# A change to a kernel

A Trainium2 kernel in raw Bass. Each change is traced through the code before it is run; then its result is given, and at the end why.

## The inputs

The reference program's inputs, by name, type and shape:

~~~text
dense_ctx: float32 [1024, 16]
ids: int32 [1024, 32]
tbl_0: float32 [125000, 32]
tbl_1: float32 [125000, 32]
tbl_2: float32 [125000, 32]
tbl_3: float32 [1250, 32]
tbl_4: float32 [1000, 32]
tbl_5: float32 [1000, 32]
tbl_6: float32 [1250, 32]
tbl_7: float32 [12500, 32]
tbl_8: float32 [1250, 32]
tbl_9: float32 [125000, 32]
tbl_10: float32 [1000, 32]
tbl_11: float32 [125000, 32]
tbl_12: float32 [1000, 32]
tbl_13: float32 [12500, 32]
tbl_14: float32 [1250, 32]
tbl_15: float32 [12500, 32]
tbl_16: float32 [12500, 32]
tbl_17: float32 [1250, 32]
tbl_18: float32 [1250, 32]
tbl_19: float32 [125000, 32]
tbl_20: float32 [125000, 32]
tbl_21: float32 [12500, 32]
tbl_22: float32 [12500, 32]
tbl_23: float32 [1250, 32]
tbl_24: float32 [1000, 32]
tbl_25: float32 [1000, 32]
tbl_26: float32 [12500, 32]
tbl_27: float32 [1250, 32]
tbl_28: float32 [1250, 32]
tbl_29: float32 [1000, 32]
tbl_30: float32 [1000, 32]
tbl_31: float32 [1250, 32]
W_top1: float32 [272, 512]
b_top1: float32 [512]
W_top2: float32 [512, 256]
b_top2: float32 [256]
W_top3: float32 [256, 1]
L0_rec_filter_0: float32 [1, 1024, 128]
L0_rec_filter_1: float32 [1, 4096, 128]
~~~

## The kernel

This version passes the check below. Parts that the changes do not touch are left out, as marked.

~~~python
from contextlib import ExitStack
import concourse.bass as bass
from concourse import mybir
F32 = mybir.dt.float32
F32R = mybir.dt.float32r
BF16 = mybir.dt.bfloat16
I32 = mybir.dt.int32
U32 = mybir.dt.uint32
ALU = mybir.AluOpType
ACT = mybir.ActivationFunctionType
AX = mybir.AxisListType
P = 128
FIELDS = 32
DIM = 32
BATCH = 1024
N1 = 128
N2 = 128
COLS = 512
B_TILE = COLS // DIM
TILES = BATCH // B_TILE
BLOCKS = BATCH // P
T_BLOCK = TILES // BLOCKS
PARTS = 3
XROWS = PARTS * FIELDS
H_CHUNK = 8
M_CHUNK = P // H_CHUNK
FORMS = FIELDS // H_CHUNK
TURNS = N1 // M_CHUNK
MG = TURNS // 2
GROUPS = 2 * FORMS
GCOLS = MG * COLS
S_CHUNK = P // FIELDS
SHIFTS = FIELDS // 2 // S_CHUNK
HALF = FIELDS // 2
KINDS = "PFPPPPFV"
LEAD = {"P": 5, "V": 5, "F": 1}
FULL = [g for g in range(GROUPS) if KINDS[g] == "F"]
SPLIT = [g for g in range(GROUPS) if KINDS[g] != "F"]
ON_POOL = [g for g in range(GROUPS) if KINDS[g] == "P"]
ON_DVE = [g for g in range(GROUPS) if KINDS[g] == "V"]
Z_RING = 3
HI_RING = 4
LO_RING = 3
POOL_CUTS = 1
MAKES = [sorted(((s + LEAD[KINDS[g]]) // GROUPS, g) for g in range(GROUPS)
                if (s + LEAD[KINDS[g]]) % GROUPS == g) for s in range(GROUPS)]
L1_AT = (3, 7)
ORDER = [made for step in MAKES for made in step]
AHEAD_OF = {g: ahead for ahead, g in ORDER}
FIRST = [g for ahead, g in ORDER if ahead]
LAST = [g for ahead, g in ORDER if not ahead]
MADE = FIRST + LAST
PAIRS = [MADE[2 * f:2 * f + 2] for f in range(FORMS)]
FORM_OF = [MADE.index(g) // 2 for g in range(GROUPS)]
HALF_OF = [MADE.index(g) % 2 for g in range(GROUPS)]
FORMS_AT = {0: (0, 2), 1: (0, 3), 2: (1, 0), 6: (1, 1)}
SELECTORS = FORMS + 1 + SHIFTS + 1
# ... lines 58 to 61 left out
CTX = 16
def ring_slot(parity, g, size):
    return (len(SPLIT) * parity + SPLIT.index(g)) % size
def slot_before(parity, g, size):
    at = len(SPLIT) * parity + SPLIT.index(g)
    back = next(n for n in range(1, 2 * len(SPLIT) + 1) if (at - n) % (2 * len(SPLIT)) % size == at % size)
    r = SPLIT.index(g) - back
    return -(r // len(SPLIT)), SPLIT[r % len(SPLIT)]
LAST_IN = sorted((max(g for g in SPLIT if ring_slot((TILES - 1) % 2, g, Z_RING) == n), n) for n in range(Z_RING))
T1_SLOT, T2_SLOT, H_SLOT = (n for _, n in LAST_IN)
def build_dlrm(nc, ctx_t, ids, tables, w_top1, b_top1, w_top2, b_top2, w_top3, filt0, filt0_t, filt1, selectors, out):
    es = ExitStack()
    with es:
        def sb(name, shape, dt):
            return es.enter_context(nc.sbuf_tensor(name, shape, dt))
        def sem(name):
            return es.enter_context(nc.semaphore(name))
        idx_now = sb("idx_now", [P, FIELDS], I32)
        emb = sb("emb", [P, FIELDS, DIM], F32)
        emb_t = sb("emb_t", [P, DIM, 32], F32)
        parts = sb("parts", [P, PARTS, 2, DIM, B_TILE], BF16)
        xs = sb("xs", [XROWS, 2 * T_BLOCK * COLS], BF16)
        sel = sb("sel", [XROWS, SELECTORS, P], BF16)
        rep = sb("rep", [P, COLS], F32)
        z1 = sb("z1", [P, MG, COLS], F32)
        z1_half = sb("z1_half", [3 * 32, COLS], F32)
        half_hl = sb("half_hl", [3 * 32, COLS], F32R)
        w0_lhh = sb("w0_lhh", [3 * 32, N1], F32R)
        w0 = sb("w0", [P, SHIFTS + 1, N1], F32)
        w1_hi = sb("w1_hi", [P, len(SPLIT), MG, N2], F32R)
        w1_lo = sb("w1_lo", [P, len(SPLIT), MG, N2], F32R)
        w1_full = sb("w1_full", [P, len(FULL), MG, N2], F32)
        prev = sb("prev", [P, 2, TURNS, COLS], F32)
        z = sb("z", [P, Z_RING + 1, GCOLS], F32)
        z_hi = sb("z_hi", [P, HI_RING, GCOLS], F32R)
        z_lo = sb("z_lo", [P, LO_RING, GCOLS], F32R)
        cur2 = sb("cur2", [P, DIM, B_TILE], F32)
        sums = sb("sums", [P, 2, BATCH], F32)
        ids_sb = sums[:, 1, BATCH - BLOCKS * FIELDS:BATCH].bitcast(I32).rearrange("p (k f) -> p k f", k=BLOCKS)
        w1_in_ring = z[:].rearrange("p r c -> p (r c)")[:, 0:len(SPLIT) * MG * N2]
        bias1 = sb("bias1", [P, TOP1 // P], F32)
        bias2 = sb("bias2", [P, TOP2 // P], F32)
        w3 = sb("w3", [P, TOP2 // P], F32)
        w0_t = z[:, Z_RING, 0:(SHIFTS + 1) * N1].rearrange("p (s n) -> p s n", n=N1)
        t1_w = z[:, T1_SLOT, 0:2 * TOP1].rearrange("p (k n) -> p k n", k=2)
        t1_wc = z[0:CTX, T1_SLOT, 2 * TOP1:3 * TOP1]
        t2_w = z[:, T2_SLOT, 0:4 * TOP2].rearrange("p (k n) -> p k n", k=4)
        ctx_sb = z[0:CTX, T2_SLOT, 4 * TOP2:4 * TOP2 + BATCH]
        hidden = [z[:, H_SLOT, :], z[:, Z_RING, :]]
        emb_tiles = emb_t[:].rearrange("p d (s b) -> p s d b", s=2)
        y = emb_t[0:1, :, :].rearrange("p d b -> p (d b)")
        ps = es.enter_context(nc.psum_tensor("ps", [P, 8, COLS], F32))
        X_BANK, S_BANK, ACC1, ACC2 = 0, 2, 4, 6
        ids_in = sem("ids_in")
        w0_in = sem("w0_in")
# ... lines 117 to 122 left out
        emb_taken = sem("emb_taken")
        part_ready = sem("part_ready")
        rest_ready = sem("rest_ready")
        parts_ready = sem("parts_ready")
        xs_first = sem("xs_first")
        xs_ready = sem("xs_ready")
        sel_ready = sem("sel_ready")
        w0_ready = sem("w0_ready")
        w1_hi_ready = sem("w1_hi_ready")
        w1_lo_ready = sem("w1_lo_ready")
        s_ready = sem("s_ready")
        rep_ready = sem("rep_ready")
        z1_ready = sem("z1_ready")
        half_hi = sem("half_hi")
        half_lo = sem("half_lo")
        w0_hi = sem("w0_hi")
        w0_lo = sem("w0_lo")
        l1_done = sem("l1_done")
        relu1_done = sem("relu1_done")
        sum1_done = sem("sum1_done")
# ... lines 143 to 150 left out
        cur2_free = sem("cur2_free")
# ... lines 152 to 154 left out
        TURN_DMAS = (2 * (MG - 1), 2 * (TURNS - MG))
        XS_DMAS = 4 * PARTS
        def spread_to(k):
            return 16 * XS_DMAS * k + 16 * (XS_DMAS - PARTS)
        def groups_to(t, g):
            return GROUPS * t + (g + 1)
        def made_to(t, g):
            if isinstance(t, int) and t == 0 and AHEAD_OF[g]:
                return FIRST.index(g) + 1
            if isinstance(t, int) and t == TILES - 1 and not AHEAD_OF[g]:
                return len(FIRST) + GROUPS * t + LAST.index(g) + 1
            return GROUPS * (t - AHEAD_OF[g]) + (len(FIRST) + ORDER.index((AHEAD_OF[g], g)) + 1)
        def rank(kind, t, g):
            return len(kind) * t + (kind.index(g) + 1)
        def z_slot(parity, g):
            return Z_RING if g in FULL else ring_slot(parity, g, Z_RING)
        def form_to(t, f):
            return FORMS * t + (f + 1)
        def reused(t, g, size):
            return not (isinstance(t, int) and slot_before(t % 2, g, size)[0] > t)
        def makes(t, parity, s):
            return [(t + ahead, g, parity ^ ahead) for ahead, g in MAKES[s]
                    if not (ahead and isinstance(t, int) and t == TILES - 1)]
        def at_start(t):
            return isinstance(t, int) and t == 0
        def every_tile(eng, tile):
            tile(0, 0, True)
            with eng.Fori(0, (TILES - 4) // 2) as i:
                tile(2 * i + 1, 1, True)
                tile(2 * i + 2, 0, True)
            tile(TILES - 3, 1, True)
            tile(TILES - 2, 0, False)
            tile(TILES - 1, 1, False)
        def every_tile_by_block(eng, tile):
            tile(0, 0, True)
            with eng.Fori(0, BLOCKS - 1) as k:
                tile(T_BLOCK * k + 1, 1, True)
                for part in range(PARTS):
                    tile(T_BLOCK * k + 2 + part, part % 2, True, k + 1, part)
                with eng.Fori(0, 2) as i:
                    tile(T_BLOCK * k + 2 * i + 5, 1, True)
                    tile(T_BLOCK * k + 2 * i + 6, 0, True)
            with eng.Fori(0, 2) as i:
                tile(TILES - T_BLOCK + 2 * i + 1, 1, True)
                tile(TILES - T_BLOCK + 2 * i + 2, 0, True)
            tile(TILES - 3, 1, True)
            tile(TILES - 2, 0, False)
            tile(TILES - 1, 1, False)
        block = es.enter_context(nc.Block())
        @block.sync
        def _(sp):
            sp.dma_start(ids_sb, ids.rearrange("(k p) f -> p k f", p=P)).then_inc(ids_in, 16)
            sp.dma_start(z[0:XROWS, 2, 0:SELECTORS * P], selectors).then_inc(sel_in, 16)
            sp.dma_start(w0[:], filt0).then_inc(w0_in, 16)
            sp.dma_start(w0_t, filt0_t).then_inc(w0_in, 16)
            sp.dma_start(w1_in_ring, filt1[:, 0:len(SPLIT) * MG * N2]).then_inc(w1_in, 16)
            for n in range(len(FULL)):
                sp.dma_start(w1_full[:, n, :, :].rearrange("p m n -> p (m n)"),
                             filt1[:, (len(SPLIT) + n) * MG * N2:(len(SPLIT) + n + 1) * MG * N2]).then_inc(small_in, 16)
            with nc.allow_non_contiguous_dma(reason="a few hundred bias and weight elements"):
                sp.dma_start(bias1[:], b_top1.rearrange("(c p) -> p c", p=P)).then_inc(small_in, 16)
                sp.dma_start(bias2[:], b_top2.rearrange("(c p) -> p c", p=P)).then_inc(small_in, 16)
                sp.dma_start(w3[:], w_top3.rearrange("(c p) o -> p (c o)", p=P)).then_inc(small_in, 16)
            def value(x):
                return x if isinstance(x, int) else sp.snap(x)
            def spread_parts(k):
                ready = value(k + 1)
                places = [value((k % 2) * (T_BLOCK * COLS) + q * 2 * COLS) for q in range(4)]
                sp.wait_ge(parts_ready, ready)
                for q, at in enumerate(places):
                    for part in range(PARTS):
                        sp.dma_start(xs[part * FIELDS:(part + 1) * FIELDS, bass.ds(at, 2 * COLS)],
                                     parts[q * 32:(q + 1) * 32, part, :, :, :].rearrange("p s d b -> p (s d b)")
                                     ).then_inc(xs_first if isinstance(k, int) and q == 0 else xs_ready, 16)
            def turn_prev(t, parity):
                ready = value(t + 1)
                sp.wait_ge(relu1_done, ready)
                for turn in range(1, TURNS):
                    cut = P - turn * M_CHUNK
                    done = turned[parity][turn // MG]
                    sp.dma_start(prev[0:cut, parity, turn, :],
                                 prev[turn * M_CHUNK:P, parity, 0, :]).then_inc(done, 16)
                    sp.dma_start(prev[cut:P, parity, turn, :],
                                 prev[0:turn * M_CHUNK, parity, 0, :]).then_inc(done, 16)
            spread_parts(0)
            turn_prev(0, 0)
            turn_prev(1, 1)
            def tile(t, parity, more, block=None, part=None):
                if not at_start(t) and not (isinstance(t, int) and t == TILES - 1):
                    turn_prev(t + 1, 1 - parity)
                if part == PARTS - 1:
                    spread_parts(block)
            every_tile_by_block(sp, tile)
            for g, _ in LAST_IN[:2]:
                if g in ON_POOL:
                    sp.wait_ge(lo_pool, rank(ON_POOL, TILES - 1, g))
                else:
                    sp.wait_ge(lo_dve, rank(ON_DVE, TILES - 1, g))
            sp.dma_start(t1_w, w_top1[0:2 * P, :].rearrange("(k p) n -> p k n", p=P)).then_inc(tower_in, 16)
            sp.dma_start(t1_wc, w_top1[2 * P:2 * P + CTX, :]).then_inc(tower_in, 16)
            sp.dma_start(ctx_sb, ctx_t).then_inc(tower_in, 16)
            sp.dma_start(t2_w, w_top2.rearrange("(k p) n -> p k n", p=P)).then_inc(tower_in, 16)
            sp.wait_ge(t_act, 14)
            sp.dma_start(out.rearrange("b o -> o b"), y).then_inc(y_out, 16)
            sp.wait_ge(y_out, 16)
        @block.gpsimd
        def _(pool):
            def gather(k, fields, idx):
                for f in fields:
                    nc.gpsimd.indirect_dma_start(
                        emb[:, f, :], None, tables[f],
                        bass.IndirectOffsetOnAxis(idx[:, f:f + 1].bitcast(U32), 0)).then_inc(gathered, 16)
            pool.wait_ge(ids_in, 16)
            gather(0, range(FIELDS), ids_sb[:, 0, :])
# ... lines 269 to 272 left out
            def low_part(t, g, parity):
                if g not in ON_POOL:
                    return
                pool.wait_ge(hi_ready, rank(SPLIT, t, g))
                back, used = slot_before(parity, g, LO_RING)
                if reused(t, g, LO_RING):
                    pool.wait_ge(mm_done, groups_to(t - back, used))
                for n in range(POOL_CUTS):
                    c = slice(n * GCOLS // POOL_CUTS, (n + 1) * GCOLS // POOL_CUTS)
                    last = nc.gpsimd.tensor_tensor(z_lo[:, ring_slot(parity, g, LO_RING), c],
                                                   z[:, z_slot(parity, g), c],
                                                   z_hi[:, ring_slot(parity, g, HI_RING), c].bitcast(F32),
                                                   ALU.subtract)
                last.then_inc(lo_pool, 1)
            for g in FIRST:
                low_part(0, g, 0)
            def tile(t, parity, k=None, fields=()):
                left = list(fields)
                for s in range(GROUPS):
                    for made in makes(t, parity, s):
                        low_part(*made)
                        if left and made[1] in ON_POOL:
                            gather(k, [left.pop(0)], idx_now)
                if left:
                    gather(k, left, idx_now)
            shares = [5, 5, 5, 5, 5, 4, 3, 0]
            by_tile = [range(sum(shares[:n]), sum(shares[:n + 1])) for n in range(T_BLOCK)]
            def half_before(k):
                for n in range(2):
                    tile(T_BLOCK * k + n + 1, (n + 1) % 2, k + 1, by_tile[6 + n])
            def half_after(k, more):
                if more:
                    pool.wait_ge(gathered, 16 * FIELDS * (k + 2))
                    nc.gpsimd.tensor_copy(idx_now[:], ids_sb[:, bass.ds(k + 2, 1), :].rearrange(
                        "p o f -> p (o f)")).then_inc(idx_ready, 1)
                    pool.wait_ge(idx_ready, k + 2)
                    pool.wait_ge(emb_taken, k + 2)
                for n in range(6):
                    tile(T_BLOCK * k + n + 3, (n + 1) % 2, k + 2, by_tile[n] if more else ())
# ... lines 312 to 322 left out
        def _(act):
            act.wait_ge(sel_in, 16)
            nc.scalar.activation(sel[:].rearrange("p k n -> p (k n)"), z[0:XROWS, 2, 0:SELECTORS * P],
                                 ACT.Copy).then_inc(sel_ready, 1)
            act.wait_ge(w0_ready, 1)
            nc.scalar.activation(w0_lhh[:], w0[0:96, SHIFTS, :], ACT.Copy).then_inc(w0_hi, 1)
            act.wait_ge(w1_in, 16)
            nc.scalar.activation(w1_hi[:].rearrange("p g m n -> p (g m n)"), w1_in_ring,
                                 ACT.Copy).then_inc(w1_hi_ready, 1)
            act.wait_ge(w1_hi_ready, 1)
            act.sem_inc(acc2_free, 2)
            def take_rep(t, first=False):
                act.wait_ge(s_ready, 4 * t + 1)
                if not first:
                    act.wait_ge(z1_ready, 3 * t)
                nc.scalar.activation(rep[:], ps[:, S_BANK, :], ACT.Copy).then_inc(rep_ready, 1)
            def relu1(t, parity, first=False):
                act.wait_ge(l1_done, t + 1)
                if not first:
                    act.wait_ge(z_ready, made_to(t - 2, LAST[-1]))
                    for half in range(2):
                        act.wait_ge(turned[parity][half], 16 * TURN_DMAS[half] * (t // 2))
                    act.wait_ge(sum1_done, t - 1)
                nc.scalar.activation(prev[:, parity, 0, :], ps[:, ACC1 + parity, :], ACT.Relu).then_inc(relu1_done, 1)
            def relu2(t, parity):
                act.wait_ge(mm_done, GROUPS * (t + 1))
                act.wait_ge(cur2_free, t + 1)
                nc.scalar.activation(cur2[:].rearrange("p d b -> p (d b)"), ps[:, ACC2 + parity, :],
                                     ACT.Relu).then_inc(acc2_free, 1)
            def high_part(t, g, parity):
                if g not in SPLIT:
                    return
                act.wait_ge(z_ready, made_to(t, g))
                back, used = slot_before(parity, g, HI_RING)
                if reused(t, g, HI_RING):
                    act.wait_ge(mm_done, groups_to(t - back, used))
                nc.scalar.activation(z_hi[:, ring_slot(parity, g, HI_RING), :], z[:, z_slot(parity, g), :],
                                     ACT.Copy).then_inc(hi_ready, 1)
            def high_half(t, first=False):
                act.wait_ge(z1_ready, 3 * t + 3)
                if not first:
                    act.wait_ge(l1_done, t)
                nc.scalar.activation(half_hl[:], z1_half[:], ACT.Copy).then_inc(half_hi, 1)
            def cast_part(k, part):
                if part == 0:
                    act.wait_ge(emb_taken, k + 1)
                    if not isinstance(k, int):
                        act.wait_ge(xs_ready, spread_to(k - 1))
                else:
                    act.wait_ge(rest_ready, 2 * k + part)
                nc.scalar.activation(parts[:, part, :, :, :], emb_tiles, ACT.Copy).then_inc(
                    parts_ready if part == PARTS - 1 else part_ready, 1)
            for part in range(PARTS):
                cast_part(0, part)
            for t in range(2):
                take_rep(t, t == 0)
                if t == 1:
                    high_part(0, FIRST[0], 0)
                high_half(t, t == 0)
                relu1(t, t, True)
            for g in FIRST[1:]:
                high_part(0, g, 0)
            def tile(t, parity, more, block=None, part=None):
                for s in range(GROUPS):
                    if block is not None and s == 3:
                        cast_part(block, part)
                    if s == 0 and not at_start(t) and not (isinstance(t, int) and t == TILES - 1):
                        relu1(t + 1, 1 - parity)
                    if more and s == 0:
                        take_rep(t + 2)
                    if s == 1 and not at_start(t):
                        relu2(t - 1, 1 - parity)
                    for made in makes(t, parity, s):
                        high_part(*made)
                    if more and s == 4:
                        high_half(t + 2)
            every_tile_by_block(act, tile)
            relu2(TILES - 1, 1)
            act.wait_ge(small_in, 16 * (3 + len(FULL)))
            act.wait_ge(mm_done, GROUPS * TILES)
            for half in range(2):
                for o in range(4):
                    act.wait_ge(t_mm, 4 * half + o + 1)
                    nc.scalar.activation(hidden[half][:, o * COLS:(o + 1) * COLS], ps[:, 4 * half + o, :],
                                         ACT.Relu, bias=bias1[:, o:o + 1]).then_inc(t_act, 1)
            for half in range(2):
                for o in range(2):
                    act.wait_ge(t_mm, 8 + 2 * half + o + 1)
                    nc.scalar.activation(z1[:, 2 * half + o, :], ps[:, 2 * half + o, :],
                                         ACT.Relu, bias=bias2[:, o:o + 1]).then_inc(t_act, 1)
            for half in range(2):
                act.wait_ge(t_mm, 12 + half + 1)
                nc.scalar.activation(y[0:1, half * COLS:(half + 1) * COLS], ps[0:1, 4 + half, :],
                                     ACT.Copy).then_inc(t_act, 1)
        @block.vector
        def _(dve):
            def take_emb(k):
                dve.wait_ge(gathered, 16 * FIELDS * (k + 1))
                if not isinstance(k, int):
                    dve.wait_ge(parts_ready, k)
                nc.vector.transpose(emb_t[:], emb[:].rearrange("p h d -> p d h")).then_inc(emb_taken, 1)
            def take_rest(k, part):
                dve.wait_ge(part_ready, 2 * k + part + 1)
                nc.vector.tensor_tensor(emb_tiles, emb_tiles, parts[:, part, :, :, :],
                                        ALU.subtract).then_inc(rest_ready, 1)
            def z1_part(t, n, first=False):
                dve.wait_ge(s_ready, 4 * t + 2 + n)
                if n == 0:
                    dve.wait_ge(rep_ready, t + 1)
                    if not first:
                        dve.wait_ge(l1_done, t)
                if n < 2:
                    nc.vector.tensor_tensor(z1[:, 2 * n:2 * n + 2, :], ps[:, S_BANK:S_BANK + 2, :],
                                            rep[:, None, :].to_broadcast([P, 2, COLS]), ALU.mult).then_inc(z1_ready, 1)
                else:
                    nc.vector.tensor_tensor(z1_half[:], ps[0:96, S_BANK, :], rep[0:96, :],
                                            ALU.mult).then_inc(z1_ready, 1)
            def sum1(t, parity):
                dve.wait_ge(relu1_done, t + 1)
                nc.vector.tensor_reduce(sums[:, 0, bass.ds(B_TILE * t, B_TILE)],
                                        prev[:, parity, 0, :].rearrange("p (d b) -> p b d", d=DIM),
                                        AX.X, ALU.add).then_inc(sum1_done, 1)
            def sum2(t):
                dve.wait_ge(acc2_free, t + 3)
                nc.vector.tensor_reduce(sums[:, 1, bass.ds(B_TILE * t, B_TILE)],
                                        cur2[:].rearrange("p d b -> p b d"), AX.X, ALU.add).then_inc(cur2_free, 1)
            def product(t, g, parity):
                half = HALF_OF[g]
                dve.wait_ge(x_ready, form_to(t, FORM_OF[g]))
                if g in FIRST[:2]:
                    dve.wait_ge(turned[parity][half], 16 * TURN_DMAS[half] * (t // 2 + 1))
                if g in FULL:
                    n = FULL.index(g) - 1
                    if n >= 0 or not at_start(t):
                        dve.wait_ge(mm_done, groups_to(t, FULL[n]) if n >= 0 else groups_to(t - 1, FULL[n]))
                elif reused(t, g, Z_RING):
                    back, used = slot_before(parity, g, Z_RING)
                    if used in ON_POOL:
                        dve.wait_ge(lo_pool, rank(ON_POOL, t - back, used))
                    else:
                        dve.wait_ge(lo_dve, rank(ON_DVE, t - back, used))
                nc.vector.tensor_tensor(z[:, z_slot(parity, g), :].rearrange("p (m c) -> p m c", m=MG),
                                        ps[:, X_BANK + FORM_OF[g] % 2, None, :].to_broadcast([P, MG, COLS]),
                                        prev[:, parity, half * MG:(half + 1) * MG, :], ALU.mult).then_inc(z_ready, 1)
            def low_part(t, g, parity):
                if g not in ON_DVE:
                    return
                dve.wait_ge(hi_ready, rank(SPLIT, t, g))
                back, used = slot_before(parity, g, LO_RING)
                if reused(t, g, LO_RING):
                    dve.wait_ge(mm_done, groups_to(t - back, used))
                nc.vector.tensor_tensor(z_lo[:, ring_slot(parity, g, LO_RING), :], z[:, z_slot(parity, g), :],
                                        z_hi[:, ring_slot(parity, g, HI_RING), :].bitcast(F32),
                                        ALU.subtract).then_inc(lo_dve, 1)
            def low_half(t):
                dve.wait_ge(half_hi, t + 1)
                nc.vector.tensor_tensor(half_hl[64:96, :], z1_half[64:96, :], half_hl[64:96, :].bitcast(F32),
                                        ALU.subtract).then_inc(half_lo, 1)
            nc.vector.memset(cur2[:], 0.0).then_inc(cur2_free, 1)
            dve.wait_ge(w0_in, 32)
            nc.vector.tensor_tensor(w0[:], w0[:], w0_t, ALU.add).then_inc(w0_ready, 1)
            dve.wait_ge(w0_hi, 1)
            nc.vector.tensor_tensor(w0_lhh[0:32, :], w0[0:32, SHIFTS, :], w0_lhh[0:32, :].bitcast(F32),
                                    ALU.subtract).then_inc(w0_lo, 1)
            dve.wait_ge(w1_hi_ready, 1)
            nc.vector.tensor_tensor(w1_lo[:].rearrange("p g m n -> p (g m n)"), w1_in_ring,
                                    w1_hi[:].rearrange("p g m n -> p (g m n)").bitcast(F32),
                                    ALU.subtract).then_inc(w1_lo_ready, 1)
            dve.wait_ge(w1_lo_ready, 1)
            dve.wait_ge(sel_ready, 1)
            take_emb(0)
            take_rest(0, 0)
            take_rest(0, 1)
            for t in range(2):
                for n in range(3):
                    if t == 1 and n == 2:
                        product(0, FIRST[0], 0)
                    z1_part(t, n, t == 0)
                low_half(t)
                if t == 0:
                    sum1(0, 0)
            def lows(pending, made):
                for one in pending:
                    low_part(*one)
                return [one for one in made if one[1] in ON_DVE]
            assert all(g in ON_POOL for g in FIRST)
            for g in FIRST[1:]:
                product(0, g, 0)
            def tile(t, parity, more, block=None, part=None):
                pending = []
                for s in range(GROUPS):
                    if block is not None and s == 2:
                        take_emb(block) if part == 0 else take_rest(block, part - 1)
                    if more and 1 <= s <= 3:
                        z1_part(t + 2, s - 1)
                    if s == 2 and not (isinstance(t, int) and t == TILES - 1):
                        sum1(t + 1, 1 - parity)
                    if s == 4 and not at_start(t):
                        sum2(t - 1)
                    made = makes(t, parity, s)
                    for one in made:
                        product(*one)
                    if made:
                        pending = lows(pending, made)
                    if more and s == 6:
                        low_half(t + 2)
                lows(pending, [])
# ... lines 530 to 532 left out
        def _(pe):
            def columns(t):
                return xs[:, bass.ds((t % (2 * T_BLOCK)) * COLS, COLS)]
            def spread(bank, form, t):
                return nc.tensor.matmul(ps[:, bank, :], sel[:, form, :], columns(t), start=True, stop=True)
            def l1_piece(t, n, first=False):
                if n == 0:
                    if isinstance(t, int) and t < 2:
                        pe.wait_ge(xs_first, 16 * PARTS)
                    else:
                        pe.wait_ge(xs_ready, spread_to(t // T_BLOCK))
                    if not first:
                        pe.wait_ge(z1_ready, 3 * t)
                    spread(S_BANK, FORMS, t).then_inc(s_ready, 1)
                elif n == 1:
                    pe.wait_ge(rep_ready, t + 1)
                    spread(S_BANK, FORMS + 1, t)
                    spread(S_BANK + 1, FORMS + 2, t).then_inc(s_ready, 1)
                elif n == 2:
                    pe.wait_ge(z1_ready, 3 * t + 1)
                    spread(S_BANK, FORMS + 3, t)
                    spread(S_BANK + 1, FORMS + 4, t).then_inc(s_ready, 1)
                else:
                    pe.wait_ge(z1_ready, 3 * t + 2)
                    spread(S_BANK, FORMS + 5, t).then_inc(s_ready, 1)
            def l1_matmuls(t, parity, n, first=False):
                if n == 0:
                    pe.wait_ge(z1_ready, 3 * t + 2)
                    if not first:
                        pe.wait_ge(relu1_done, t - 1)
                acc = ps[:, ACC1 + parity, :]
                for s in (2 * n, 2 * n + 1):
                    nc.tensor.matmul(acc, w0[:, s, :], z1[:, s, :], start=(s == 0), stop=False)
                if n == 1:
                    pe.wait_ge(half_lo, t + 1)
                    nc.tensor.matmul(acc, w0_lhh[:], half_hl[:], start=False, stop=True).then_inc(l1_done, 1)
            def x_form(t, f):
                if f >= 2:
                    pe.wait_ge(z_ready, made_to(t, PAIRS[f - 2][1]))
                elif not at_start(t):
                    pe.wait_ge(z_ready, made_to(t - 1, PAIRS[f + 2][1]))
                spread(X_BANK + f % 2, f, t).then_inc(x_ready, 1)
            def group(t, g, parity):
                acc = ps[:, ACC2 + parity, :]
                if g in FULL:
                    pe.wait_ge(z_ready, made_to(t, g))
                    for m in range(MG):
                        last = nc.tensor.matmul(acc, w1_full[:, FULL.index(g), m, :],
                                                z[:, Z_RING, m * COLS:(m + 1) * COLS],
                                                start=(g == 0 and m == 0), stop=(g == GROUPS - 1 and m == MG - 1))
                else:
                    hi = z_hi[:, ring_slot(parity, g, HI_RING), :]
                    lo = z_lo[:, ring_slot(parity, g, LO_RING), :]
                    pe.wait_ge(hi_ready, rank(SPLIT, t, g))
                    for m in range(MG):
                        c = slice(m * COLS, (m + 1) * COLS)
                        nc.tensor.matmul(acc, w1_lo[:, SPLIT.index(g), m, :], hi[:, c], start=(g == 0 and m == 0), stop=False)
                        nc.tensor.matmul(acc, w1_hi[:, SPLIT.index(g), m, :], hi[:, c], start=False, stop=False)
                    if g in ON_POOL:
                        pe.wait_ge(lo_pool, rank(ON_POOL, t, g))
                    else:
                        pe.wait_ge(lo_dve, rank(ON_DVE, t, g))
                    for m in range(MG):
                        c = slice(m * COLS, (m + 1) * COLS)
                        last = nc.tensor.matmul(acc, w1_hi[:, SPLIT.index(g), m, :], lo[:, c], start=False,
                                                stop=(g == GROUPS - 1 and m == MG - 1))
                last.then_inc(mm_done, 1)
            pe.wait_ge(sel_ready, 1)
            pe.wait_ge(w0_ready, 1)
            pe.wait_ge(w0_lo, 1)
            for t in range(2):
                for n in range(4):
                    l1_piece(t, n, t == 0)
# ... lines 606 to 609 left out
                l1_matmuls(t, t, 1, True)
            pe.wait_ge(w1_lo_ready, 1)
            pe.wait_ge(small_in, 16 * (3 + len(FULL)))
            def tile(t, parity, more):
                pe.wait_ge(acc2_free, t + 1)
                for g in range(GROUPS):
                    if more and g < 4:
                        l1_piece(t + 2, g)
                    if g in FORMS_AT:
                        ahead, f = FORMS_AT[g]
                        if not (ahead and isinstance(t, int) and t == TILES - 1):
                            x_form(t + ahead, f)
                    group(t, g, parity)
                    if more and g in L1_AT:
                        l1_matmuls(t + 2, parity, L1_AT.index(g))
            every_tile(pe, tile)
            pe.wait_ge(tower_in, 64)
            pe.wait_ge(z_ready, GROUPS * TILES)
            for half in range(2):
                c = slice(half * COLS, (half + 1) * COLS)
                pe.wait_ge(cur2_free, TILES - 31 if half == 0 else TILES + 1)
                for o in range(4):
                    n = slice(o * P, (o + 1) * P)
                    acc = ps[:, 4 * half + o, :]
                    nc.tensor.matmul(acc, t1_wc[:, n], ctx_sb[:, c], start=True, stop=False)
                    nc.tensor.matmul(acc, t1_w[:, 0, n], sums[:, 0, c], start=False, stop=False)
                    nc.tensor.matmul(acc, t1_w[:, 1, n], sums[:, 1, c], start=False, stop=True).then_inc(t_mm, 1)
            for half in range(2):
                pe.wait_ge(t_act, 4 * (half + 1))
                for o in range(2):
                    for k in range(4):
# ... lines 641 to 643 left out
            for half in range(2):
                pe.wait_ge(t_act, 8 + 2 * (half + 1))
                for k in range(2):
                    last = nc.tensor.matmul(ps[0:1, 4 + half, :], w3[:, k:k + 1], z1[:, 2 * half + k, :],
                                            start=(k == 0), stop=(k == 1))
                last.then_inc(t_mm, 1)
def selector_matrix():
    import numpy as np
    sel = np.zeros((PARTS, FIELDS, SELECTORS, P), np.float32)
    for row in range(P):
        j, low = row // 32, row % 32
        for f in range(FORMS):
            sel[:, H_CHUNK * f + row // M_CHUNK, f, row] = 1.0
        sel[:, low, FORMS, row] = 1.0
        for s in range(SHIFTS):
            sel[:, (low + S_CHUNK * s + j) % FIELDS, FORMS + 1 + s, row] = 1.0
        sel[:, (low + HALF) % FIELDS, FORMS + 1 + SHIFTS, row] = 1.0
    return sel.reshape(XROWS, SELECTORS * P)
def kernel(**inputs):
# ... lines 663 to 668 left out
    filt0 = np.zeros((P, SHIFTS + 1, N1), np.float32)
    filt0_t = np.zeros((P, SHIFTS + 1, N1), np.float32)
# ... lines 671 to 693 left out
    d = {n: nc.dram_tensor(n, x.shape, mybir.dt.from_np(x.dtype), kind="ExternalInput").ap() for n, x in arrays.items()}
    out = nc.dram_tensor("y_dram", (BATCH, 1), F32, kind="ExternalOutput").ap()
# ... lines 696 to 700 left out
~~~

## The check

Each version is built for the chip and then run in the instruction-level simulator with its race detector on. The run must end, and the outputs must be finite and agree with the reference within bounds. A version can fail by a data race, a semaphore race, a deadlock, NaN or inf, wrong values, a read of memory that it has not written, or a refusal by the build. The simulator fills memory that was never written with NaN and refuses most reads of bytes that still belong to an earlier tile.

## Change 1, to the kernel above

~~~diff
--- before.py
+++ after.py
@@ -32,6 +32,7 @@
 S_CHUNK = P // FIELDS
 SHIFTS = FIELDS // 2 // S_CHUNK
 HALF = FIELDS // 2
+Z1_SPLIT = 1
 KINDS = "PFPPPPFV"
 LEAD = {"P": 5, "V": 5, "F": 1}
 FULL = [g for g in range(GROUPS) if KINDS[g] == "F"]
@@ -67,6 +68,8 @@
     back = next(n for n in range(1, 2 * len(SPLIT) + 1) if (at - n) % (2 * len(SPLIT)) % size == at % size)
     r = SPLIT.index(g) - back
     return -(r // len(SPLIT)), SPLIT[r % len(SPLIT)]
+HIGH_FIRST_AT = 2
+LOW_FIRST_AT = 3
 LAST_IN = sorted((max(g for g in SPLIT if ring_slot((TILES - 1) % 2, g, Z_RING) == n), n) for n in range(Z_RING))
 T1_SLOT, T2_SLOT, H_SLOT = (n for _, n in LAST_IN)
 def build_dlrm(nc, ctx_t, ids, tables, w_top1, b_top1, w_top2, b_top2, w_top3, filt0, filt0_t, filt1, selectors, out):
@@ -79,15 +82,18 @@
         idx_now = sb("idx_now", [P, FIELDS], I32)
         emb = sb("emb", [P, FIELDS, DIM], F32)
         emb_t = sb("emb_t", [P, DIM, 32], F32)
-        parts = sb("parts", [P, PARTS, 2, DIM, B_TILE], BF16)
+        part_now = sb("part_now", [P, 2, DIM, B_TILE], BF16)
         xs = sb("xs", [XROWS, 2 * T_BLOCK * COLS], BF16)
         sel = sb("sel", [XROWS, SELECTORS, P], BF16)
         rep = sb("rep", [P, COLS], F32)
         z1 = sb("z1", [P, MG, COLS], F32)
-        z1_half = sb("z1_half", [3 * 32, COLS], F32)
         half_hl = sb("half_hl", [3 * 32, COLS], F32R)
         w0_lhh = sb("w0_lhh", [3 * 32, N1], F32R)
-        w0 = sb("w0", [P, SHIFTS + 1, N1], F32)
+        w0 = sb("w0", [P, SHIFTS - Z1_SPLIT, N1], F32)
+        w0_hi = sb("w0_hi", [P, Z1_SPLIT, N1], F32R)
+        w0_lo = sb("w0_lo", [P, Z1_SPLIT, N1], F32R)
+        z1_hi = sb("z1_hi", [P, Z1_SPLIT, COLS], F32R)
+        z1_lo = sb("z1_lo", [P, Z1_SPLIT, COLS], F32R)
         w1_hi = sb("w1_hi", [P, len(SPLIT), MG, N2], F32R)
         w1_lo = sb("w1_lo", [P, len(SPLIT), MG, N2], F32R)
         w1_full = sb("w1_full", [P, len(FULL), MG, N2], F32)
@@ -96,13 +102,16 @@
         z_hi = sb("z_hi", [P, HI_RING, GCOLS], F32R)
         z_lo = sb("z_lo", [P, LO_RING, GCOLS], F32R)
         cur2 = sb("cur2", [P, DIM, B_TILE], F32)
+        z1_half = cur2[0:3 * 32, :, :].rearrange("p d b -> p (d b)")
         sums = sb("sums", [P, 2, BATCH], F32)
         ids_sb = sums[:, 1, BATCH - BLOCKS * FIELDS:BATCH].bitcast(I32).rearrange("p (k f) -> p k f", k=BLOCKS)
         w1_in_ring = z[:].rearrange("p r c -> p (r c)")[:, 0:len(SPLIT) * MG * N2]
         bias1 = sb("bias1", [P, TOP1 // P], F32)
         bias2 = sb("bias2", [P, TOP2 // P], F32)
         w3 = sb("w3", [P, TOP2 // P], F32)
-        w0_t = z[:, Z_RING, 0:(SHIFTS + 1) * N1].rearrange("p (s n) -> p s n", n=N1)
+        w0_in_ring = z[:, Z_RING, 0:2 * (SHIFTS + 1) * N1].rearrange("p (h s n) -> p h s n", h=2, n=N1)
+        first_parts = z[:, Z_RING, 0:PARTS * COLS].bitcast(BF16).rearrange(
+            "p (r s d b) -> p r s d b", r=PARTS, s=2, d=DIM)
         t1_w = z[:, T1_SLOT, 0:2 * TOP1].rearrange("p (k n) -> p k n", k=2)
         t1_wc = z[0:CTX, T1_SLOT, 2 * TOP1:3 * TOP1]
         t2_w = z[:, T2_SLOT, 0:4 * TOP2].rearrange("p (k n) -> p k n", k=4)
@@ -123,7 +132,6 @@
         emb_taken = sem("emb_taken")
         part_ready = sem("part_ready")
         rest_ready = sem("rest_ready")
-        parts_ready = sem("parts_ready")
         xs_first = sem("xs_first")
         xs_ready = sem("xs_ready")
         sel_ready = sem("sel_ready")
@@ -135,8 +143,10 @@
         z1_ready = sem("z1_ready")
         half_hi = sem("half_hi")
         half_lo = sem("half_lo")
-        w0_hi = sem("w0_hi")
-        w0_lo = sem("w0_lo")
+        z1_hi_ready = sem("z1_hi_ready")
+        z1_lo_ready = sem("z1_lo_ready")
+        w0_hi_ready = sem("w0_hi_ready")
+        w0_lo_ready = sem("w0_lo_ready")
         l1_done = sem("l1_done")
         relu1_done = sem("relu1_done")
         sum1_done = sem("sum1_done")
@@ -156,6 +166,8 @@
         XS_DMAS = 4 * PARTS
         def spread_to(k):
             return 16 * XS_DMAS * k + 16 * (XS_DMAS - PARTS)
+        def part_to(k, part):
+            return PARTS * k + (part + 1)
         def groups_to(t, g):
             return GROUPS * t + (g + 1)
         def made_to(t, g):
@@ -205,8 +217,8 @@
         def _(sp):
             sp.dma_start(ids_sb, ids.rearrange("(k p) f -> p k f", p=P)).then_inc(ids_in, 16)
             sp.dma_start(z[0:XROWS, 2, 0:SELECTORS * P], selectors).then_inc(sel_in, 16)
-            sp.dma_start(w0[:], filt0).then_inc(w0_in, 16)
-            sp.dma_start(w0_t, filt0_t).then_inc(w0_in, 16)
+            sp.dma_start(w0_in_ring[:, 0, :, :], filt0).then_inc(w0_in, 16)
+            sp.dma_start(w0_in_ring[:, 1, :, :], filt0_t).then_inc(w0_in, 16)
             sp.dma_start(w1_in_ring, filt1[:, 0:len(SPLIT) * MG * N2]).then_inc(w1_in, 16)
             for n in range(len(FULL)):
                 sp.dma_start(w1_full[:, n, :, :].rearrange("p m n -> p (m n)"),
@@ -217,15 +229,22 @@
                 sp.dma_start(w3[:], w_top3.rearrange("(c p) o -> p (c o)", p=P)).then_inc(small_in, 16)
             def value(x):
                 return x if isinstance(x, int) else sp.snap(x)
-            def spread_parts(k):
-                ready = value(k + 1)
+            def spread_first():
+                for q in range(4):
+                    for part in range(PARTS):
+                        if q == 0:
+                            sp.wait_ge(part_ready, part_to(0, part))
+                        sp.dma_start(xs[part * FIELDS:(part + 1) * FIELDS, q * 2 * COLS:(q + 1) * 2 * COLS],
+                                     first_parts[q * 32:(q + 1) * 32, part, :, :, :].rearrange(
+                                         "p s d b -> p (s d b)")).then_inc(xs_first if q == 0 else xs_ready, 16)
+            def spread_part(k, part):
+                ready = value(part_to(k, part))
                 places = [value((k % 2) * (T_BLOCK * COLS) + q * 2 * COLS) for q in range(4)]
-                sp.wait_ge(parts_ready, ready)
+                sp.wait_ge(part_ready, ready)
                 for q, at in enumerate(places):
-                    for part in range(PARTS):
-                        sp.dma_start(xs[part * FIELDS:(part + 1) * FIELDS, bass.ds(at, 2 * COLS)],
-                                     parts[q * 32:(q + 1) * 32, part, :, :, :].rearrange("p s d b -> p (s d b)")
-                                     ).then_inc(xs_first if isinstance(k, int) and q == 0 else xs_ready, 16)
+                    sp.dma_start(xs[part * FIELDS:(part + 1) * FIELDS, bass.ds(at, 2 * COLS)],
+                                 part_now[q * 32:(q + 1) * 32, :, :, :].rearrange("p s d b -> p (s d b)")
+                                 ).then_inc(xs_ready, 16)
             def turn_prev(t, parity):
                 ready = value(t + 1)
                 sp.wait_ge(relu1_done, ready)
@@ -236,14 +255,14 @@
                                  prev[turn * M_CHUNK:P, parity, 0, :]).then_inc(done, 16)
                     sp.dma_start(prev[cut:P, parity, turn, :],
                                  prev[0:turn * M_CHUNK, parity, 0, :]).then_inc(done, 16)
-            spread_parts(0)
+            spread_first()
             turn_prev(0, 0)
             turn_prev(1, 1)
             def tile(t, parity, more, block=None, part=None):
                 if not at_start(t) and not (isinstance(t, int) and t == TILES - 1):
                     turn_prev(t + 1, 1 - parity)
-                if part == PARTS - 1:
-                    spread_parts(block)
+                if block is not None:
+                    spread_part(block, part)
             every_tile_by_block(sp, tile)
             for g, _ in LAST_IN[:2]:
                 if g in ON_POOL:
@@ -325,7 +344,8 @@
             nc.scalar.activation(sel[:].rearrange("p k n -> p (k n)"), z[0:XROWS, 2, 0:SELECTORS * P],
                                  ACT.Copy).then_inc(sel_ready, 1)
             act.wait_ge(w0_ready, 1)
-            nc.scalar.activation(w0_lhh[:], w0[0:96, SHIFTS, :], ACT.Copy).then_inc(w0_hi, 1)
+            nc.scalar.activation(w0_lhh[:], w0_in_ring[0:96, 0, SHIFTS, :], ACT.Copy).then_inc(w0_hi_ready, 1)
+            nc.scalar.activation(w0_hi[:], w0_in_ring[:, 0, 0:Z1_SPLIT, :], ACT.Copy).then_inc(w0_hi_ready, 1)
             act.wait_ge(w1_in, 16)
             nc.scalar.activation(w1_hi[:].rearrange("p g m n -> p (g m n)"), w1_in_ring,
                                  ACT.Copy).then_inc(w1_hi_ready, 1)
@@ -347,6 +367,8 @@
             def relu2(t, parity):
                 act.wait_ge(mm_done, GROUPS * (t + 1))
                 act.wait_ge(cur2_free, t + 1)
+                if not (isinstance(t, int) and t >= TILES - 2):
+                    act.wait_ge(half_lo, t + 3)
                 nc.scalar.activation(cur2[:].rearrange("p d b -> p (d b)"), ps[:, ACC2 + parity, :],
                                      ACT.Relu).then_inc(acc2_free, 1)
             def high_part(t, g, parity):
@@ -362,20 +384,26 @@
                 act.wait_ge(z1_ready, 3 * t + 3)
                 if not first:
                     act.wait_ge(l1_done, t)
-                nc.scalar.activation(half_hl[:], z1_half[:], ACT.Copy).then_inc(half_hi, 1)
+                nc.scalar.activation(half_hl[:], z1_half, ACT.Copy).then_inc(half_hi, 1)
+            def high_first(t):
+                act.wait_ge(z1_ready, 3 * t + 1)
+                nc.scalar.activation(z1_hi[:], z1[:, 0:Z1_SPLIT, :], ACT.Copy).then_inc(z1_hi_ready, 1)
             def cast_part(k, part):
                 if part == 0:
                     act.wait_ge(emb_taken, k + 1)
-                    if not isinstance(k, int):
-                        act.wait_ge(xs_ready, spread_to(k - 1))
                 else:
                     act.wait_ge(rest_ready, 2 * k + part)
-                nc.scalar.activation(parts[:, part, :, :, :], emb_tiles, ACT.Copy).then_inc(
-                    parts_ready if part == PARTS - 1 else part_ready, 1)
+                if isinstance(k, int):
+                    place = first_parts[:, part, :, :, :]
+                else:
+                    act.wait_ge(xs_ready, spread_to(k - 1) + 64 * part)
+                    place = part_now[:]
+                nc.scalar.activation(place, emb_tiles, ACT.Copy).then_inc(part_ready, 1)
             for part in range(PARTS):
                 cast_part(0, part)
             for t in range(2):
                 take_rep(t, t == 0)
+                high_first(t)
                 if t == 1:
                     high_part(0, FIRST[0], 0)
                 high_half(t, t == 0)
@@ -394,6 +422,8 @@
                         relu2(t - 1, 1 - parity)
                     for made in makes(t, parity, s):
                         high_part(*made)
+                    if more and s == HIGH_FIRST_AT:
+                        high_first(t + 2)
                     if more and s == 4:
                         high_half(t + 2)
             every_tile_by_block(act, tile)
@@ -419,11 +449,12 @@
             def take_emb(k):
                 dve.wait_ge(gathered, 16 * FIELDS * (k + 1))
                 if not isinstance(k, int):
-                    dve.wait_ge(parts_ready, k)
+                    dve.wait_ge(part_ready, part_to(k - 1, PARTS - 1))
                 nc.vector.transpose(emb_t[:], emb[:].rearrange("p h d -> p d h")).then_inc(emb_taken, 1)
             def take_rest(k, part):
-                dve.wait_ge(part_ready, 2 * k + part + 1)
-                nc.vector.tensor_tensor(emb_tiles, emb_tiles, parts[:, part, :, :, :],
+                dve.wait_ge(part_ready, part_to(k, part))
+                place = first_parts[:, part, :, :, :] if isinstance(k, int) else part_now[:]
+                nc.vector.tensor_tensor(emb_tiles, emb_tiles, place,
                                         ALU.subtract).then_inc(rest_ready, 1)
             def z1_part(t, n, first=False):
                 dve.wait_ge(s_ready, 4 * t + 2 + n)
@@ -435,7 +466,7 @@
                     nc.vector.tensor_tensor(z1[:, 2 * n:2 * n + 2, :], ps[:, S_BANK:S_BANK + 2, :],
                                             rep[:, None, :].to_broadcast([P, 2, COLS]), ALU.mult).then_inc(z1_ready, 1)
                 else:
-                    nc.vector.tensor_tensor(z1_half[:], ps[0:96, S_BANK, :], rep[0:96, :],
+                    nc.vector.tensor_tensor(z1_half, ps[0:96, S_BANK, :], rep[0:96, :],
                                             ALU.mult).then_inc(z1_ready, 1)
             def sum1(t, parity):
                 dve.wait_ge(relu1_done, t + 1)
@@ -474,16 +505,26 @@
                 nc.vector.tensor_tensor(z_lo[:, ring_slot(parity, g, LO_RING), :], z[:, z_slot(parity, g), :],
                                         z_hi[:, ring_slot(parity, g, HI_RING), :].bitcast(F32),
                                         ALU.subtract).then_inc(lo_dve, 1)
+            def low_first(t):
+                dve.wait_ge(z1_hi_ready, t + 1)
+                nc.vector.tensor_tensor(z1_lo[:], z1[:, 0:Z1_SPLIT, :],
+                                        z1_hi[:].bitcast(F32), ALU.subtract).then_inc(z1_lo_ready, 1)
             def low_half(t):
                 dve.wait_ge(half_hi, t + 1)
                 nc.vector.tensor_tensor(half_hl[64:96, :], z1_half[64:96, :], half_hl[64:96, :].bitcast(F32),
                                         ALU.subtract).then_inc(half_lo, 1)
             nc.vector.memset(cur2[:], 0.0).then_inc(cur2_free, 1)
             dve.wait_ge(w0_in, 32)
-            nc.vector.tensor_tensor(w0[:], w0[:], w0_t, ALU.add).then_inc(w0_ready, 1)
-            dve.wait_ge(w0_hi, 1)
-            nc.vector.tensor_tensor(w0_lhh[0:32, :], w0[0:32, SHIFTS, :], w0_lhh[0:32, :].bitcast(F32),
-                                    ALU.subtract).then_inc(w0_lo, 1)
+            w0_sum = w0_in_ring[:, 0, :, :]
+            nc.vector.tensor_tensor(w0_sum, w0_sum, w0_in_ring[:, 1, :, :], ALU.add).then_inc(w0_ready, 1)
+            dve.wait_ge(w0_ready, 1)
+            nc.vector.tensor_copy(w0[:], w0_sum[:, Z1_SPLIT:SHIFTS, :]).then_inc(w0_lo_ready, 1)
+            dve.wait_ge(w0_hi_ready, 2)
+            nc.vector.tensor_tensor(w0_lhh[0:32, :], w0_sum[0:32, SHIFTS, :], w0_lhh[0:32, :].bitcast(F32),
+                                    ALU.subtract).then_inc(w0_lo_ready, 1)
+            nc.vector.tensor_tensor(w0_lo[:], w0_sum[:, 0:Z1_SPLIT, :], w0_hi[:].bitcast(F32),
+                                    ALU.subtract).then_inc(w0_lo_ready, 1)
+            dve.wait_ge(w0_lo_ready, 3)
             dve.wait_ge(w1_hi_ready, 1)
             nc.vector.tensor_tensor(w1_lo[:].rearrange("p g m n -> p (g m n)"), w1_in_ring,
                                     w1_hi[:].rearrange("p g m n -> p (g m n)").bitcast(F32),
@@ -498,6 +539,8 @@
                     if t == 1 and n == 2:
                         product(0, FIRST[0], 0)
                     z1_part(t, n, t == 0)
+                    if n == 1:
+                        low_first(t)
                 low_half(t)
                 if t == 0:
                     sum1(0, 0)
@@ -506,6 +549,7 @@
                     low_part(*one)
                 return [one for one in made if one[1] in ON_DVE]
             assert all(g in ON_POOL for g in FIRST)
+            dve.wait_ge(xs_ready, spread_to(0))
             for g in FIRST[1:]:
                 product(0, g, 0)
             def tile(t, parity, more, block=None, part=None):
@@ -513,12 +557,14 @@
                 for s in range(GROUPS):
                     if block is not None and s == 2:
                         take_emb(block) if part == 0 else take_rest(block, part - 1)
+                    if s == 3 and not at_start(t):
+                        sum2(t - 1)
                     if more and 1 <= s <= 3:
                         z1_part(t + 2, s - 1)
+                    if more and s == LOW_FIRST_AT:
+                        low_first(t + 2)
                     if s == 2 and not (isinstance(t, int) and t == TILES - 1):
                         sum1(t + 1, 1 - parity)
-                    if s == 4 and not at_start(t):
-                        sum2(t - 1)
                     made = makes(t, parity, s)
                     for one in made:
                         product(*one)
@@ -561,8 +607,14 @@
                     if not first:
                         pe.wait_ge(relu1_done, t - 1)
                 acc = ps[:, ACC1 + parity, :]
-                for s in (2 * n, 2 * n + 1):
-                    nc.tensor.matmul(acc, w0[:, s, :], z1[:, s, :], start=(s == 0), stop=False)
+                for s in range(max(2 * n, Z1_SPLIT), 2 * n + 2):
+                    nc.tensor.matmul(acc, w0[:, s - Z1_SPLIT, :], z1[:, s, :], start=(s == Z1_SPLIT), stop=False)
+                if n == 0:
+                    pe.wait_ge(z1_lo_ready, t + 1)
+                    for s in range(Z1_SPLIT):
+                        nc.tensor.matmul(acc, w0_lo[:, s, :], z1_hi[:, s, :], start=False, stop=False)
+                        nc.tensor.matmul(acc, w0_hi[:, s, :], z1_hi[:, s, :], start=False, stop=False)
+                        nc.tensor.matmul(acc, w0_hi[:, s, :], z1_lo[:, s, :], start=False, stop=False)
                 if n == 1:
                     pe.wait_ge(half_lo, t + 1)
                     nc.tensor.matmul(acc, w0_lhh[:], half_hl[:], start=False, stop=True).then_inc(l1_done, 1)
@@ -598,8 +650,7 @@
                                                 stop=(g == GROUPS - 1 and m == MG - 1))
                 last.then_inc(mm_done, 1)
             pe.wait_ge(sel_ready, 1)
-            pe.wait_ge(w0_ready, 1)
-            pe.wait_ge(w0_lo, 1)
+            pe.wait_ge(w0_lo_ready, 3)
             for t in range(2):
                 for n in range(4):
                     l1_piece(t, n, t == 0)
~~~

### Trace

1. Hunks in order.
- Constants `Z1_SPLIT = 1`, `HIGH_FIRST_AT = 2`, `LOW_FIRST_AT = 3`.
- `parts` becomes the single buffer `part_now`; `w0` shrinks to 3 slices; new `w0_hi`, `w0_lo`, `z1_hi`, `z1_lo`.
- `z1_half` becomes a view of `cur2[0:96]`.
- `w0_in_ring` and `first_parts` are both views of `z[:, Z_RING]`.
- `parts_ready` goes; new semaphores; `part_to`.
- SP: filter DMAs land in `w0_in_ring`; `spread_first`, `spread_part`.
- ACT: `w0_lhh`, `w0_hi` copies; a `half_lo` wait in `relu2`; `high_first`; `cast_part` targets.
- DVE: `take_emb`, `take_rest` waits; `low_first`; `w0` preamble; an `xs_ready` wait; `sum2` moves to s == 3.
- PE: split matmuls in `l1_matmuls`; wait `w0_lo_ready >= 3`.

2. Layout of `z`. GCOLS = 4·512 = 2048 floats per slot. `w1_in_ring` is 6·4·128 = 3072 floats: slot 0 and half of slot 1. The selectors sit in slot 2. `w0_in_ring` is 2·5·128 = 1280 floats of slot 3, `first_parts` is 1536 floats of slot 3. These two overlap on floats 0 to 1279; neither touches `w1_in_ring`.

3. Is the first write of `first_parts` ordered after all readers of `w0_in_ring`? The readers are two ACT copies (`w0_hi_ready`) and three DVE ops (`w0_lo_ready`). DVE runs `dve.wait_ge(w0_hi_ready, 2)`, then `dve.wait_ge(w0_lo_ready, 3)`, then `take_emb(0)`, which raises `emb_taken`. `cast_part(0, 0)` waits `emb_taken >= 1`. That chain orders the overwrite after all five reads.

4. Is slot 3 overwritten by a product while SP still reads `first_parts`? MAKES gives ORDER = (1,2), (0,1), (1,3), (1,4), (0,5), (0,7), (1,0), (0,6), so FIRST = [2, 3, 4, 0], none in FULL = [1, 6]. The first write to slot 3 is `product(0, 1, 0)` at s = 0 of tile 0. Before it stands `dve.wait_ge(xs_ready, spread_to(0))` = 16·9 = 144, exactly the nine DMAs with q = 1..3. The three q = 0 DMAs count on `xs_first`; PE waits `xs_first >= 48` in `l1_piece(0, 0)` and DVE waits `s_ready` in `z1_part`. All twelve reads are complete first.

5. `part_now` and the counts. For block 1, `cast_part(1, part)` waits `xs_ready >= 144 + 64·part`: 144, 208, 272. Each `spread_part` adds 64 and waits `part_ready >= 3k + part + 1` = 4, 5, 6. The DMAs of the next part cannot issue before that cast, so 208 means exactly that part 0's four DMAs finished. After part 2 the total is 336 = `spread_to(1)`, PE's wait; block 7 ends at 144 + 7·192 = `spread_to(7)`. `take_rest(1, 0)` reads `part_now` after `part_ready >= 4`; the cast of part 1 waits `rest_ready >= 3`, raised by that read. `take_emb(1)` waits `part_to(0, 2)` = 3. Counts agree.

6. The `xs` writes now start two tiles earlier. Does `spread_part(k+1, 0)`, in tile 8k+2, overwrite the half holding block k−1 while PE reads it? The last read is `x_form(8k−1, 3)` in PE tile 8k−1, ahead of that tile's groups. ACT's cast at s = 3 of tile 8k+2 follows `relu2(8k+1)` with `mm_done >= 8(8k+2)`. The DMA waits on that cast through `part_ready`, so the order holds. SP blocks on `part_ready` until ACT's s = 3 of tile t; the next `turn_prev(t+2)` feeds `product(t+2, 2)` in tile t+1, later than that cast needs, so no cycle forms.

7. `z1_hi`, `z1_lo`. `high_first(t)` waits `z1_ready >= 3t+1`. That write followed `dve.wait_ge(l1_done, t)`, so PE's reads of `z1_hi`, `z1_lo` for t−1 are complete; the matmuls finish in program order. `low_first(t)` waits `z1_hi_ready >= t+1`; PE waits `z1_lo_ready >= t+1`. The next overwrite of `z1[:, 0]` waits `l1_done >= t+1`, downstream of both. In the prologue for t = 1, ACT's `high_first(1)` needs `z1_part(1, 0)`, which precedes `product(0, 2, 0)` on DVE: no cycle. Lines 606 to 609, which hold part of PE's prologue, are left out.

8. Accumulation. For n = 0 the range is s = 1 only with `start=True`, then three accumulating matmuls; n = 1 runs s = 2, 3 against `w0[:, 1]`, `w0[:, 2]`, copied from `w0_sum[:, 1:4]`. Indices match. The new F32R operands are written by ACT copy and DVE subtract into SBUF and read by PE from SBUF, 128 partitions, 512 columns: legal shapes.

9. `cur2` shared with `z1_half`, steady state. In tile t, ACT s = 1: `relu2(t−1)` writes `cur2` after `cur2_free >= t` and `half_lo >= t+2`, raised by `low_half(t+1)` in DVE tile t−1. That covers both readers of the earlier `z1_half`, since `low_half` waits `half_hi`. For t−1 = 61 the wait is 64, and `low_half` runs 64 times (t = 0..63): reachable. In DVE s = 3: `sum2(t−1)` reads all of `cur2`, and the very next DVE instruction is `z1_part(t+2, 2)`, writing `cur2[0:96]`. Its only wait is `dve.wait_ge(s_ready, 4 * t + 2 + n)`, a PE count. Does PE's `l1_piece(t+2, 3)` depend on `sum2(t−1)`? It waits `z1_ready >= 3(t+2)+2`, raised at s = 2, before `sum2`. No wait on `cur2_free` stands between read and overwrite; first met at tile 1. The Trainium skill, page "VectorE: DVE Perf Modes", says the drain between DVE ops is a start-to-start gap and not a visibility fence; for a write after a read on the same engine the Trainium skill does not say it is safe. The kernel elsewhere waits on its own engine for such cases, as in `dve.wait_ge(w1_lo_ready, 1)` before `z` is overwritten. This pair has no semaphore order.

10. The same alias in the prologue. `nc.vector.memset(cur2[:], 0.0).then_inc(cur2_free, 1)` writes `cur2`; `z1_part(0, 2)` writes `cur2[0:96]` later. The only waits on `cur2_free` are in `relu2` and PE's tower, both afterwards. Later DVE instructions complete and are waited on between them (`w0_ready`, `w0_lo_ready`), which orders the memset if completions on DVE count in order; this one is doubtful, not certain.

11. Space. Freed per partition: `parts` 6144 → 2048, `z1_half` 2048, `w0` 2560 → 1536, together 7168 bytes. Added: 512 + 512 + 2048 + 2048 = 5120 bytes. The total falls by 2048.

12. Weighing. Counts, deadlock candidates, accumulation and space all close. The open item is step 9: `sum2(t−1)` reading `cur2` and the adjacent `z1_part(t+2, 2)` overwriting it with no semaphore between them, on every schedule from tile 1 on. Step 10 is a weaker, earlier candidate of the same kind. Values would stay right if DVE's queue order alone suffices, and the version would then pass. The forecast is a data race on `cur2`.

Verdict before the run: it fails with a data race (chance of passing: 42 in 100).

### Result

The version failed with a data race.

~~~text
RaceCondition: Single-core race (core 0)
WRITE(cur2) without proper synchronization with prior op READ(cur2) which is DVE instruction #46, but this WRITE is only synchronized with DVE instructions through #43.
Prior Instruction I-2345 : DVE TensorReduce out=[dt.float32@sums_set:R[DVE_tmp_2352][[2048, 128], [1, 16]]] in=[dt.float32@cur2_set:[[512, 128], [1, 16], [16, 32]]] op=AluOpType.add axis=AxisListType.X  update:S[cur2_free]++1
Current Instruction I-2357 : DVE TensorTensor wait:S[s_ready]>=R[DVE_tmp_2354] out=[dt.float32@cur2_set:[[512, 96], [1, 512]]] in=[dt.float32@ps_set+1024:[[4096, 96], [1, 512]], dt.float32@rep_set:[[512, 96], [1, 512]]] op=AluOpType.mult  update:S[z1_ready]++1
~~~

## Trying a fix

Step 9 found this: the prior op #46 is the `sum2` reduction reading `cur2`, and the 96-partition write is `z1_part` with n = 2. Its wait on `s_ready` orders DVE only through #43. The write needs `cur2_free` at t-1, and at least at 1, which also covers step 10's memset.

~~~diff
--- before.py
+++ after.py
@@ -467,4 +467,5 @@
                                             rep[:, None, :].to_broadcast([P, 2, COLS]), ALU.mult).then_inc(z1_ready, 1)
                 else:
+                    dve.wait_ge(cur2_free, max(t - 1, 1) if isinstance(t, int) else t - 1)
                     nc.vector.tensor_tensor(z1_half, ps[0:96, S_BANK, :], rep[0:96, :],
                                             ALU.mult).then_inc(z1_ready, 1)
~~~

The memset raises `cur2_free` to 1 and `sum2(u)` to u+2. Before `z1_part(t, 2)` the last reduction is `sum2(t-3)`, so t-1 is exact; for t up to 2 the memset's 1 is enough. The counted increment always stands earlier on DVE, so no cycle arises, and no space is added. The opposite direction is held by `half_lo` in `relu2`. What remains is a hidden fault elsewhere, or wrong values from the left-out lines. Chance of passing: 86 in 100.

The patched version passed the check.

The run confirms that a wait on `cur2_free` at t-1 before the n = 2 write satisfies the race detector, and that the failure hid no second fault that the check sees; it was not run on a chip. The patch cures the fault and keeps the whole change. Its floor of 1 for t up to 2 covers only the memset, a pair that the failing run passed without report, so that part is not shown to be needed.

## Why change 1 failed

The deciding rule comes from the message: for the race detector, DVE queue order alone does not order a write after a read. Before the change `z1_half` was its own tensor, and `relu2` overwrote `cur2` only after `act.wait_ge(cur2_free, t + 1)`.

The Trainium skill, page "VectorE: DVE Perf Modes", reports stale data for a same-engine read after a write. This pair is a write after a read, so harm on a chip is unsettled.

The trace in hindsight. Step 9 decided it, and the result settles the doubt in step 12: the checker does not accept DVE queue order for this pair. Step 4 is false in its lists. `MAKES` gives `ORDER` = (0,1), (0,5), (0,7), (1,0), (0,6), (1,2), (1,3), (1,4), so `FIRST` is [0, 2, 3, 4]. Its conclusion holds, because no group of `FIRST` is in `FULL` and `product(0, 1, 0)` is still the first write to slot 3. The wrong list carries into steps 6 and 7: the first product fed by `turn_prev(t+2)` is `product(t+2, 0)`, and the prologue's first product is `product(0, 0, 0)`. Step 6 also places `x_form(8k−1, 3)` ahead of its tile's groups, while `FORMS_AT` puts it at g = 1, after group 0. Step 3 leaves out the in-place add, which also reads `w0_in_ring` and is ordered by `dve.wait_ge(w0_ready, 1)`. None of these slips changes the forecast. Step 10's memset candidate was not reported, though it comes earlier in the run: the failing version got past this pair, and the patched version orders it explicitly through `cur2_free`. Step 7 rested partly on the left-out lines of PE's prologue and said so.

To carry over. When a change places a buffer inside another tensor, list every reader of the old bytes and find a semaphore wait, direct or through a chain of waits, or an explicit drain, that orders the new write after that read. The check applies when both sit on VectorE, because the race detector does not take queue order alone as enough.
